# A change to a kernel

A Trainium2 kernel in raw Bass. Each change is traced through the code before it is run; then its result is given, and at the end why.

## The inputs

From the reference program:

~~~python
kernel_name = 'mk_lm_tower_d1_tok_ids1024_r4_bd65de'
~~~

The reference program's inputs, by name, type and shape:

~~~text
x: int32 [32, 128]
L0_tok_emb0: float32 [5000, 256]
L0_tok_emb1: float32 [10000, 64]
L0_tok_emb2: float32 [10000, 16]
L0_tok_emb3: float32 [7000, 4]
L0_tok_proj0: float32 [256, 256]
L0_tok_proj1: float32 [256, 64]
L0_tok_proj2: float32 [256, 16]
L0_tok_proj3: float32 [256, 4]
L0_attn_w1_w: float32 [256, 256]
L0_attn_w1_b: float32 [256]
L0_attn_v1_w: float32 [256, 256]
L0_attn_v1_b: float32 [256]
L0_attn_w2_w: float32 [256, 256]
L0_attn_w2_b: float32 [256]
L0_attn_conv_w: float32 [256, 1, 3]
L0_attn_A: float32 [256, 16]
L0_attn_B_ssm: float32 [256, 16]
L0_attn_C_ssm: float32 [256, 16]
L0_attn_D_ssm: float32 [256]
L0_ffn_t_emb: float32 [4, 256]
L0_ffn_sw1: float32 [256, 512]
L0_ffn_sb1: float32 [512]
L0_ffn_sw3: float32 [256, 512]
L0_ffn_sb3: float32 [512]
L0_ffn_sw2: float32 [512, 256]
L0_ffn_sb2: float32 [256]
L0_ffn_w1: float32 [8, 256, 256]
L0_ffn_b1: float32 [8, 256]
L0_ffn_w2: float32 [8, 256, 256]
L0_ffn_b2: float32 [8, 256]
~~~

## The kernel

This version passes the check below. Parts that the changes do not touch are left out, as marked.

~~~python
from contextlib import ExitStack
import concourse.bass as bass
from concourse import mybir
F32 = mybir.dt.float32
F32R = mybir.dt.float32r
F16 = mybir.dt.float16
I32 = mybir.dt.int32
ALU = mybir.AluOpType
ACT = mybir.ActivationFunctionType
AX_X = mybir.AxisListType.X
P = 128
BATCH, SEQ, D = 32, 128, 256
VOCAB = 32000
CAT = 384
KC = CAT // P
HALVES = D // P
RES = 8
GROUPS = BATCH * SEQ // (P * RES)
GTOK = P * RES
BLK = 512
STATES = 16
HS = 512
HR = 256
UNITS = 8
EMB_SCALE = float(D) ** 0.5
EPS = 1e-5
CH = 16
NQ = D // CH
TRIGHT, TLEFT = 4, 6
TRING = TRIGHT + TLEFT
YLEN = 256
PAIRS = CH // 2
HALF = SEQ // 2
C_W1B, C_V1B, C_CONV = 0, 2, 4
C_A, C_B, C_C, C_D = 10, 42, 74, 106
C_SB1, C_SB3, C_B1 = 108, 112, 116
NSMALL = 132
OLD, SHARED, NEW = range(3)
PLAN = [(OLD, 0, 0), (OLD, 1, 1), (SHARED, 0, 2), (SHARED, 1, 0), (SHARED, 2, 2), (SHARED, 3, 0), (NEW, 0, 2), (NEW, 1, 3)]
def slot_of(r):
    return 3 * r % RES
def tower(nc, ids, table, small, rows, w_a, w_b, w_e, kernel_rows, h_rows, out):
    ctx = ExitStack()
    with ctx:
        _tower(nc, ctx, ids, table, small, rows, w_a, w_b, w_e, kernel_rows, h_rows, out)
def _tower(nc, ctx, ids, table, small, rows, w_a, w_b, w_e, kernel_rows, h_rows, out):
    def sem(name):
        return ctx.enter_context(nc.semaphore(name))
    def sb(stack, name, shape, dt, side):
        return stack.enter_context(nc.sbuf_tensor(name, shape, dt, side=side))
    R, L = "right", "left"
# ... lines 52 to 56 left out
    w2_bias = bias_row[:, 0:1, :]
# ... lines 58 to 72 left out
    power = flat[:, 0:HALVES * STATES * SEQ].rearrange("p (s t) -> p s t", t=SEQ)
# ... lines 74 to 90 left out
    x_sil = sb(mem_a, "x_sil", [P, 4, 4, SEQ], F32, L)
    wv_hi = sb(mem_a, "wv_hi", [P, 2, HALVES, D], F32R, L)
    wv_lo = sb(mem_a, "wv_lo", [P, 2, HALVES, D], F32R, L)
    abar = sb(mem_a, "abar", [P, 7, HALVES * STATES], F32, L)
    k_row = sb(mem_a, "k_row", [P, YLEN, 2, 2], F16, L)
    mem_a.close()
    mem_t = ExitStack()
    toep_l = sb(mem_t, "toep_l", [P, TLEFT, PAIRS, SEQ, 2, 2], F16, L)
    mem_t.close()
    zc_hi = sb(ctx, "zc_hi", [P, GROUPS, HALVES, P], F32R, L)
    zc_lo = sb(ctx, "zc_lo", [P, GROUPS, HALVES, P], F32R, L)
    ex1_hi = sb(ctx, "ex1_hi", [P, 2, BLK], F32R, L)
    ex1_lo = sb(ctx, "ex1_lo", [P, 2, BLK], F32R, L)
    h_in = sb(ctx, "h_in", [P, 2, GROUPS, D], F32, L)
    sw_hi = sb(ctx, "sw_hi", [P, 6, BLK], F32R, L)
    sw_lo = sb(ctx, "sw_lo", [P, 6, BLK], F32R, L)
# ... lines 107 to 114 left out
    h2n = sb(ctx, "h2n", [P, 4, D], F32, R)
    h2nT_hi = sb(ctx, "h2nT_hi", [P, 2, HALVES, BLK], F32R, R)
    h2nT_lo = sb(ctx, "h2nT_lo", [P, 2, HALVES, BLK], F32R, R)
    hid_hi = sb(ctx, "hid_hi", [P, 4, BLK], F32R, R)
    hid_lo = sb(ctx, "hid_lo", [P, 4, BLK], F32R, R)
# ... lines 120 to 122 left out
    ps = [ctx.enter_context(nc.psum_tensor(f"ps{i}", [P, BLK], F32)) for i in range(8)]
    CATP, EMBP, HNP, XP, MM = ps[0:2], ps[2:4], ps[4], ps[5], ps[6:8]
    ids_in = sem("ids_in")
    vec_in = sem("vec_in")
    wa_in = sem("wa_in")
    rows_in = sem("rows_in")
    ident_step = sem("ident_step")
    half_set = sem("half_set")
    pad_zero = sem("pad_zero")
    row_zero = sem("row_zero")
    wa_hi = sem("wa_hi")
    wa_lo = sem("wa_lo")
    abar_done = sem("abar_done")
    k_step = sem("k_step")
    k_out = sem("k_out")
    bias_step = sem("bias_step")
    idx_copied = sem("idx_copied")
    cat_zero = sem("cat_zero")
# ... lines 141 to 148 left out
    aggr_done = sem("aggr_done")
    eps_done = sem("eps_done")
    rstd_done = sem("rstd_done")
    shift_done = sem("shift_done")
    hn_first = sem("hn_first")
# ... lines 154 to 165 left out
    x_lo_done = sem("x_lo_done")
    toep_in = [sem(f"toep_in{s}") for s in range(TRING)]
    ssm_done = sem("ssm_done")
    y_act = sem("y_act")
    y_dve = sem("y_dve")
# ... lines 171 to 177 left out
    ex_done = sem("ex_done")
    h_back = [sem(f"h_back{s}") for s in range(2)]
    h_biased = sem("h_biased")
    zc_hi_done = sem("zc_hi_done")
# ... lines 182 to 185 left out
    aggr2_done = sem("aggr2_done")
    eps2_done = sem("eps2_done")
    rstd2_done = sem("rstd2_done")
    h2n_done = sem("h2n_done")
    h2_biased = sem("h2_biased")
# ... lines 191 to 201 left out
    def f32(ap):
        return ap.bitcast(F32)
    def need(eng, signal, count, passed=None, value=1):
        if isinstance(count, int):
            if count > 0:
                eng.wait_ge(signal, count)
            return
        if passed is not None:
            eng.compute_val(count)
            eng.wait_ge(passed, value)
        eng.wait_ge(signal, count)
    def phase_a(i):
        def there(back):
            return 0 <= i - back < GROUPS if isinstance(i, int) else True
        out_ = []
        def add(name, back, index):
            if there(back):
                out_.append((name, i - back if back else i, index))
# ... lines 220 to 248 left out
    def need_hn(eng, i, r):
        if isinstance(i, int) and i <= 0:
            if i == 0:
                eng.wait_ge(hn_first, r + 1)
        else:
            need(eng, hn_done, RES * (i - 1) + r + 1)
    def run_phase_a(eng, tasks):
        def body(i):
            for name, group, index in phase_a(i):
                if name in tasks:
                    tasks[name](group, index)
        body(0)
        body(1)
        with eng.Fori(2, GROUPS) as i:
            body(i)
        body(GROUPS)
        body(GROUPS + 1)
    K_STEPS = 1 + 7 + 6 + 4 + 3
    BIAS_STEPS = 3 + 2 * RES
    def hn_bank():
        return HNP[:, :].rearrange("c (r h p) -> c h p r", r=2, h=HALVES)
    def hnT_at(t, i, pair):
        v = t[:, bass.ds(i & 1, 1), :, :].rearrange("c o h (p r) -> c (o h) p r", r=RES)
        return v[:, :, :, 2 * pair:2 * pair + 2]
    def x_bank():
        return XP[:, :].rearrange("u (b c) -> u b c", b=4)
    def x_at(t, i, u):
        k, half = u // 2, u % 2
        v = t[:, half * P:(half + 1) * P, :].rearrange("u c b -> u b c")
        return v[:, bass.ds(8 * i + 4 * k, 4), :]
    def toep(q):
        slot = q % TRING
        return toep_r[:, slot, :, :, :, :] if slot < TRIGHT else toep_l[:, slot - TRIGHT, :, :, :, :]
    def y_bank(q):
        return ps[q % 4][:, :].rearrange("t (c b) -> t c b", c=CH)
    def y_at(q):
        return y_sb[:, :, q * CH:(q + 1) * CH].rearrange("t b c -> t c b")
    def yt_bank(u):
        return ps[4 * (1 - u // 8) + u % 4]
    def tr2_bank(e, g):
        bank = ps[5 if isinstance(e, int) and e == 0 and g % 2 else 7]
        return bank[:, 0:D].rearrange("c (h p) -> c h p", h=HALVES)
    def w2_bank(e, g):
        return ps[(4, 5, 6, 4)[g] if isinstance(e, int) and e == 0 else 6]
    def z_cols(e, g):
        r = (3 * e) & (RES - 1)
        v = v_sb[:, :, g * GTOK:(g + 1) * GTOK].rearrange("c h (p r) -> c h r p", r=RES)
        return v[:, :, bass.ds(r, 1), :].rearrange("c h o p -> c h (o p)")
    free = o_sb[:, :, :, :].rearrange("p a g c -> p (a g c)")
    raws = [stage[:, 0, :], stage[:, 2:4, :], stage[:, 1, :]] + [free[:, n * BLK:(n + 1) * BLK] for n in range(4)]
# ... lines 299 to 302 left out
    sources = [w_b[:, 0, :], w_e[RES - 1]] + [w_b[:, n, :] for n in range(1, 7)] + [w_e[0]]
    LO_BY = (0, 1, 0, 0, 0, 0, 0, 0, 1)
    HI_ORDER = (0, 2, 1, 3, 4, 5, 6, 7, 8)
    PIECES = [(raws[n], his[n], los[n], piece_sem[n], 16, LO_BY[n], LO_BY[:n + 1].count(LO_BY[n]), sources[n])
              for n in range(9)]
    block = ctx.enter_context(nc.Block())
    @block.sync
    def _(sp):
        sp.dma_start(x_ids[:, :, :], ids.rearrange("(g p r) -> p g r", p=P, r=RES)).then_inc(ids_in, 16)
        sp.dma_start(vec[:, :], small).then_inc(vec_in, 16)
        sp.dma_start(raw_a[:, 0:KC * D], w_a[:, 0:KC * D]).then_inc(wa_in, 16)
        def h_store(i, r):
            need(sp, h_done, RES * i + r + 1, ids_in, 16)
            sp.dma_start(h_rows[slot_of(r), :, bass.ds(i, 1), :].rearrange("p o c -> p (o c)"),
                         h_ring[:, r % 4, :]).then_inc(h_stored[r % 4], 16)
        def toep_part(q, first, n, t):
            src = bass.AP(kernel_rows.tensor, q * PAIRS * 2 * YLEN + 2 * (first + t),
                          [[2, n], [2 * YLEN, PAIRS], [1, 2 * (SEQ - t)]])
            dst = toep(q)[first:first + n, :, t:, :, :].rearrange("p j t c w -> p j (t c w)").bitcast(F32)
            sp.dma_start(dst, src).then_inc(toep_in[q % TRING], 16)
        def toep_load(q):
            if q < TRING:
                toep_part(q, 0, P, 0)
            else:
                toep_part(q, 0, HALF, HALF)
                toep_part(q, HALF, HALF, 0)
        for r in range(RES):
            h_store(0, r)
            if r == 0:
                sp.dma_start(raw_a[:, KC * D:], w_a[:, KC * D:]).then_inc(wa_in, 16)
        sp.dma_start(bias_row[:, 0:1, :], bass.AP(rows.tensor, D, [[0, P], [D, 1], [1, D]])).then_inc(rows_in, 16)
        sp.dma_start(bias_e[:, :, :], bass.AP(rows.tensor, 2 * D, [[0, P], [D, RES], [1, D]])).then_inc(rows_in, 16)
        sp.wait_ge(k_step, K_STEPS)
        sp.dma_start(kernel_rows, k_row[:, :, :, :].rearrange("p n c w -> p (n c w)").bitcast(F32)).then_inc(k_out, 16)
        sp.wait_ge(k_out, 16)
        sp.wait_ge(wa_lo, 2)
        for r in range(RES):
            h_store(1, r)
            if r % 2:
                toep_load(r // 2)
        with sp.Fori(2, GROUPS) as i:
            for r in range(RES):
                h_store(i, r)
        sp.wait_ge(hn_turned, 4 * GROUPS)
        sp.wait_ge(catT_lo_done, RES * GROUPS)
        for s in range(4):
            sp.wait_ge(h_stored[s], 16 * 2 * GROUPS)
        for q in range(TRIGHT, NQ):
            if q == TRIGHT + 4:
                sp.wait_ge(mm_done, 8 * (GROUPS - 1))
            if q >= TRING:
                sp.wait_ge(ssm_done, q - TRING + 1)
            toep_load(q)
        def h_load(e, par):
            sp.dma_start(h_in[:, par, :, :],
                         h_rows[bass.ds(e, 1), :, :, :].rearrange("o p g c -> (o p) g c")).then_inc(h_back[par], 16)
        def store(e, par):
            need(sp, o_done, GROUPS * e + GROUPS, ids_in, 16)
            r = (3 * e) & (RES - 1)
            dst = out.rearrange("(g p r) c -> r p g c", p=P, r=RES)
            sp.dma_start(dst[bass.ds(r, 1), :, :, :].rearrange("o p g c -> (o p) g c"),
                         o_sb[:, par, :, :]).then_inc(stored[par], 16)
        def piece_in(n):
            raw, _, _, signal, _, _, _, src = PIECES[n]
            sp.dma_start(raw, src).then_inc(signal, 16)
        def piece_used(n):
            sp.wait_ge(w_lo_done[PIECES[n][5]], PIECES[n][6])
        piece_in(0)
        sp.wait_ge(bias_step, BIAS_STEPS)
        sp.dma_start(w2_bias, bass.AP(rows.tensor, 0, [[0, P], [D, 1], [1, D]])).then_inc(rows_in, 16)
        sp.wait_ge(ssm_done, TRING - 3)
        h_load(0, 0)
        piece_in(1)
        piece_in(2)
        h_load(1, 1)
        sp.wait_ge(ssm_done, NQ)
        for n in range(3, 7):
            piece_in(n)
        piece_used(0)
        piece_in(7)
        piece_used(1)
        piece_in(8)
        sp.wait_ge(h2_done, GROUPS)
        h_load(2, 0)
        store(0, 0)
        h_load(3, 1)
        with sp.Fori(0, 2) as i:
            store(2 * i + 1, 1)
            h_load(2 * i + 4, 0)
            store(2 * i + 2, 0)
            h_load(2 * i + 5, 1)
        store(RES - 3, 1)
        store(RES - 2, 0)
# ... lines 396 to 399 left out
    def _(pool):
# ... lines 401 to 403 left out
        nc.gpsimd.memset(cat[:, :, :], 0.0).then_inc(cat_zero, RES)
        def gather(i, r):
            n = RES * i + r + 1
            if not isinstance(i, int) or i:
                need(pool, catT_lo_done, n - RES, half_set)
                nc.gpsimd.memset(cat[:, r, :], 0.0).then_inc(cat_zero, 1)
            nc.gpsimd.tensor_copy(idx[:, r:r + 1], x_ids[:, bass.ds(i, 1), r:r + 1].rearrange("p o r -> p (o r)")
                                  ).then_inc(idx_copied, 1)
            need(pool, idx_copied, n, half_set)
            need(pool, cat_zero, n, half_set)
            pool.indirect_dma_start(cat[:, r, :], None, table,
                                    bass.IndirectOffsetOnAxis(ap=idx[:, r:r + 1], axis=0),
                                    bounds_check=VOCAB - 1, oob_is_err=False).then_inc(gathered[r], 16)
        def power_step(n, m, s_eps, s_rstd):
            need(pool, s_eps, n + 1, half_set)
            nc.gpsimd.tensor_tensor(rstd[:, m:m + 1], rstd[:, m:m + 1], minus_half[:, :], ALU.pow).then_inc(s_rstd, 1)
        def group(i, ahead):
            for r in range(RES):
                if r or not isinstance(i, int) or i:
                    power_step(RES * i + r - 1, (r - 1) % 4, eps_done, rstd_done)
                if ahead:
                    gather(i + 1, r)
        pool.wait_ge(ids_in, 16)
        gather(0, 0)
        pool.wait_ge(ident_step, 1)
        nc.gpsimd.affine_select(out=ident[:, :], in_=ident[:, :], compare_op=ALU.not_equal, fill=1.0, base=0,
                                pattern=[[-1, P]], channel_multiplier=1).then_inc(ident_step, 1)
        for r in range(1, RES):
            gather(0, r)
        group(0, True)
        with pool.Fori(1, GROUPS - 1) as i:
            group(i, True)
        group(GROUPS - 1, False)
        power_step(RES * GROUPS - 1, (RES - 1) % 4, eps_done, rstd_done)
        steps = 0
        def link(ins):
            nonlocal steps
            steps += 1
            ins.then_inc(bias_step, 1)
            pool.wait_ge(bias_step, steps)
        pool.wait_ge(rows_in, 32)
        link(nc.gpsimd.tensor_scalar(bias_e[:, :, :], bias_e[:, :, :], 0.25, None, ALU.mult))
        link(nc.gpsimd.tensor_scalar(bias_row[:, 0, :], bias_row[:, 0, :], 0.5, None, ALU.mult))
        link(nc.gpsimd.tensor_copy(bias_row[:, 1, :], bias_e[:, RES - 1, :]))
        for e in range(RES - 1, -1, -1):
            before = bias_e[:, e - 1, :] if e else bias_row[:, 1, :]
            link(nc.gpsimd.tensor_tensor(bias_e[:, e, :], bias_e[:, e, :], before, ALU.add))
            link(nc.gpsimd.tensor_tensor(bias_e[:, e, :], bias_e[:, e, :], bias_row[:, 0, :], ALU.add))
        assert steps == BIAS_STEPS
        def expert_in(n, par):
            x = (n + (RES - 1)) & (RES - 1)
            pool.dma_start(stage[:, 2 * par:2 * par + 2, :],
                           w_e[bass.ds(x, 1), :, :, :].rearrange("o p k n -> (o p) k n")).then_inc(ex_in[par], 16)
        def expert_split(n, par, times):
            to = 1 - par
            need(pool, ex_in[par], 16 * times - 16, half_set)
            nc.gpsimd.tensor_copy(ex_hi[to][:, :, :], stage[:, 2 * par:2 * par + 2, :]).then_inc(ex_hi_done, 1)
            need(pool, ex_hi_done, n - 1, half_set)
            nc.gpsimd.tensor_tensor(ex_lo[to][:, :, :], stage[:, 2 * par:2 * par + 2, :], f32(ex_hi[to][:, :, :]),
                                    ALU.subtract).then_inc(ex_done, 1)
            need(pool, ex_done, n - 1, half_set)
        def mixer_lo(e, g):
            need(pool, zc_hi_done, GROUPS * e + g + 1, half_set)
            nc.gpsimd.tensor_tensor(zc_lo[:, g, :, :], z_cols(e, g), f32(zc_hi[:, g, :, :]),
                                    ALU.subtract).then_inc(zc_lo_done, 1)
        def mixer_bias(e, par, g):
            need(pool, h2n_done, GROUPS * e + g + 1, half_set)
            at = h2_sb[:, par, g, :]
            nc.gpsimd.tensor_tensor(at, at, bias_e[:, bass.ds(e, 1), :].rearrange("p o c -> p (o c)"),
                                    ALU.add).then_inc(h2_biased, 1)
        def mixer(e, par):
            mixer_lo(e, 0)
            mixer_lo(e, 1)
            for g in range(GROUPS):
                power_step(GROUPS * e + g, g, eps2_done, rstd2_done)
                mixer_bias(e, par, g)
                if g + 2 < GROUPS:
                    mixer_lo(e, g + 2)
        def add_w2_bias(par, times):
            need(pool, h_back[par], 16 * times, half_set)
            at = h_in[:, par, :, :]
            nc.gpsimd.tensor_tensor(at, at, w2_bias[:, :, :].broadcast_to([P, GROUPS, D]), ALU.add).then_inc(h_biased, 1)
        def slot(e, par, times, load=True, bias=True):
            mixer(e + 1, 1 - par)
            if load:
                expert_in(e + 3, 1 - par)
            need(pool, l2_done, UNITS * e + 2, half_set)
            expert_split(e + 2, par, times)
            if bias:
                add_w2_bias(par, times)
        def piece_lo(n):
            src, hi, lo, _, _, _, _, _ = PIECES[n]
            pool.wait_ge(w_hi_done, HI_ORDER.index(n) + 1)
            nc.gpsimd.tensor_tensor(lo, src, f32(hi), ALU.subtract).then_inc(w_lo_done[1], 1)
        pool.wait_ge(rows_in, 48)
        add_w2_bias(0, 1)
        piece_lo(1)
        for g in range(GROUPS):
            mixer_lo(0, g)
        for g in range(GROUPS):
            power_step(g, g, eps2_done, rstd2_done)
        piece_lo(8)
        pool.wait_ge(w_lo_done[0], LO_BY.count(0))
        expert_in(2, 0)
        for g in range(GROUPS):
            mixer_bias(0, 0, g)
        add_w2_bias(1, 1)
        slot(0, 0, 2)
        with pool.Fori(0, 2) as i:
            slot(2 * i + 1, 1, i + 2)
            slot(2 * i + 2, 0, i + 3)
        slot(5, 1, 4)
        slot(6, 0, 5, load=False, bias=False)
    @block.scalar
    def _(act):
        act.wait_ge(vec_in, 16)
        nc.scalar.activation(abar[:, 0, :], vec[:, C_A:C_A + 32], ACT.Sigmoid).then_inc(abar_done, 1)
        act.wait_ge(half_set, 1)
        nc.scalar.activation(warm_out[:, 0:1], zero[:, :], ACT.Silu)
        act.wait_ge(wa_in, 16)
        nc.scalar.copy(proj_hi[:, :, :].rearrange("p k n -> p (k n)"), raw_a[:, 0:KC * D]).then_inc(wa_hi, 1)
        def cat_hi(i, r):
            n = RES * i + r
            need(act, cat_tr, n + 1)
            nc.scalar.copy(catT_hi[:, r % 2, :, :].rearrange("p k n -> p (k n)"), CATP[r % 2][:, 0:CAT]).then_inc(catT_hi_done, 1)
        def h_out(i, r):
            n = RES * i + r
            need(act, emb_done, n + 1)
            uses = 2 * i + r // 4
            need(act, h_stored[r % 4], 16 * uses)
            need_hn(act, i - 1 if r < 4 else i, (r - 4) % RES)
            nc.scalar.mul(h_ring[:, r % 4, :], EMBP[r % 2][:, 0:D], EMB_SCALE).then_inc(h_done, 1)
        def norm(i, r):
            if not isinstance(i, int) or i:
                return
            act.wait_ge(shift_done, r + 1)
            need(act, hn_turned, r // 2 - 1)
            nc.scalar.activation(hn[:, r % 4, :], h_ring[:, r % 4, :], ACT.Identity, bias=shift[:, r % 4:r % 4 + 1],
                                 scale=rstd[:, r % 4:r % 4 + 1]).then_inc(hn_first, 1)
            if r == 1:
                act.wait_ge(wa_in, 32)
                nc.scalar.copy(wv_hi[:, :, :, :].rearrange("p a k n -> p (a k n)"), raw_a[:, KC * D:]).then_inc(wa_hi, 1)
        def hn_hi(i, pair):
            need(act, hn_turned, 4 * i + pair + 1)
            nc.scalar.copy(hnT_at(hnT_hi, i, pair), hn_bank()).then_inc(hnT_hi_done, 1)
        def x_hi_part(i, u):
            need(act, x_turned, 4 * i + u + 1)
            nc.scalar.copy(x_at(x_hi, i, u), x_bank()).then_inc(x_hi_done, 1)
        def out_(i, g):
# ... lines 553 to 561 left out
            else:
                at = v_sb[:, half, bass.ds(i * GTOK + k * BLK, BLK)]
                nc.scalar.activation(at, MM[g % 2][:, :], ACT.Silu,
                                     bias=vec[:, C_V1B + half:C_V1B + half + 1]).then_inc(mm_evac, 1)
        def silu(i, g):
            need(act, conv_done, 4 * i + g + 1)
            nc.scalar.activation(x_sil[:, g, :, ::-1], x_mid[:, g % 2, :, :], ACT.Silu).then_inc(sil_done, 1)
        act.wait_ge(pad_zero, 1)
        run_phase_a(act, {"cat": cat_hi, "emb": h_out, "norm": norm, "hn": hn_hi, "x": x_hi_part, "out": out_, "silu": silu})
        def piece_hi(n):
            src, hi, _, signal, count, _, _, _ = PIECES[n]
            act.wait_ge(signal, count)
            nc.scalar.copy(hi, src).then_inc(w_hi_done, 1)
        after = {12: (0,), 14: (2,)}
        for q in range(0, NQ, 2):
            act.wait_ge(ssm_done, q + 1)
            nc.scalar.copy(y_at(q), y_bank(q)).then_inc(y_act, 1)
            for n in after.get(q, ()):
                piece_hi(n)
        nc.scalar.activation(warm_out[:, 1:2], zero[:, :], ACT.Gelu)
        act.wait_ge(ssm_done, NQ)
        piece_hi(1)
        def zc(e, g):
            n = GROUPS * e + g
            if isinstance(e, int) and e == 0:
                act.wait_ge(z_done, 8 + 2 * g + 2)
            need(act, w2_done, n - 3)
            nc.scalar.copy(zc_hi[:, g, :, :], z_cols(e, g)).then_inc(zc_hi_done, 1)
        def turn2_hi(e, par, g):
            need(act, tr2_done, GROUPS * e + g + 1)
            nc.scalar.copy(h2nT_hi[:, par, :, g * P:(g + 1) * P], tr2_bank(e, g)).then_inc(h2nT_hi_done, 1)
        def activate(e, n):
            kind, j, bank = PLAN[n]
            need(act, up_done, UNITS * e + n + 1)
            if kind == SHARED:
                nc.scalar.activation(act_out[:, n % 4, :], ps[bank][:, :], ACT.Silu,
                                     bias=vec[:, C_SB1 + j:C_SB1 + j + 1]).then_inc(act_done, 1)
            else:
                x = (e + (RES - 1)) & (RES - 1) if kind == OLD else e
                nc.scalar.activation(act_out[:, n % 4, :], ps[bank][:, :], ACT.Gelu,
                                     bias=vec[:, bass.ds(C_B1 + 2 * x + j, 1)]).then_inc(act_done, 1)
        def hidden_hi(e, n):
            kind, j, bank = PLAN[n]
            if kind == SHARED:
                need(act, gated, 4 * e + j + 1)
            else:
                need(act, act_done, UNITS * e + n + 1)
            nc.scalar.mul(hid_hi[:, n % 4, :], act_out[:, n % 4, :], 0.5 if kind == SHARED else 0.25).then_inc(hid_hi_done, 1)
        def slot(e, par, ahead, before):
            for n in range(UNITS):
                if ahead and 1 <= n <= 4:
                    zc(e + 1, n - 1)
                if ahead and n >= 5:
                    turn2_hi(e + 1, 1 - par, n - 5)
                activate(e, n)
                if n or before:
                    hidden_hi(*((e, n - 1) if n else (e - 1, UNITS - 1)))
            if ahead:
                turn2_hi(e + 1, 1 - par, GROUPS - 1)
# ... lines 621 to 626 left out
        piece_hi(8)
        slot(0, 0, True, False)
        with act.Fori(0, 3) as i:
            slot(2 * i + 1, 1, True, True)
            slot(2 * i + 2, 0, True, True)
        slot(RES - 1, 1, False, True)
        hidden_hi(RES - 1, UNITS - 1)
    @block.vector
    def _(dve):
        nc.vector.memset(x_pad[:, :, :, :], 0.0).then_inc(pad_zero, 1)
        nc.vector.memset(k_row[:, :, :, :].rearrange("p n c w -> p (n c w)").bitcast(F32), 0.0).then_inc(row_zero, 1)
        steps = 0
        def link(ins):
            nonlocal steps
            steps += 1
            ins.then_inc(k_step, 1)
            dve.wait_ge(k_step, steps)
        dve.wait_ge(vec_in, 16)
        for half in range(HALVES):
            nc.vector.tensor_tensor(mid_bias[:, half:half + 1], vec[:, C_W1B + half:C_W1B + half + 1],
                                    vec[:, C_CONV + 3 * half + 1:C_CONV + 3 * half + 2], ALU.mult)
        link(nc.vector.tensor_tensor(power[:, :, 0], vec[:, C_B:C_B + 32], vec[:, C_C:C_C + 32], ALU.mult))
        dve.wait_ge(abar_done, 1)
        def double(k):
            n = 1 << k
            by = abar[:, k, :].rearrange("p (s o) -> p s o", o=1).broadcast_to([P, HALVES * STATES, n])
            link(nc.vector.tensor_tensor(power[:, :, n:2 * n], power[:, :, 0:n], by, ALU.mult))
            if k < 6:
                link(nc.vector.tensor_tensor(abar[:, k + 1, :], abar[:, k, :], abar[:, k, :], ALU.mult))
        def wv_split():
            dve.wait_ge(wa_hi, 2)
            nc.vector.tensor_tensor(wv_lo[:, :, :, :].rearrange("p a k n -> p (a k n)"), raw_a[:, KC * D:],
                                    f32(wv_hi[:, :, :, :].rearrange("p a k n -> p (a k n)")), ALU.subtract).then_inc(wa_lo, 1)
        def sum_states(half, t):
            link(nc.vector.tensor_reduce(k_sum[:, half, t:t + HALF],
                                         power[:, half * STATES:(half + 1) * STATES, t:t + HALF].rearrange("p s t -> p t s"),
                                         AX_X, ALU.add))
        def rows_out():
            link(nc.vector.tensor_tensor(k_sum[:, :, 0], k_sum[:, :, 0], vec[:, C_D:C_D + 2], ALU.add))
            row_hi, row_lo = [k_row[:, SEQ - 1:2 * SEQ - 1, :, w].rearrange("p t c -> p c t") for w in range(2)]
            dve.wait_ge(row_zero, 1)
            link(nc.vector.tensor_copy(row_hi, k_sum[:, :, :]))
            link(nc.vector.tensor_tensor(row_lo, k_sum[:, :, :], row_hi, ALU.subtract))
            assert steps == K_STEPS
        for k in range(5):
            double(k)
        dve.wait_ge(wa_hi, 1)
        nc.vector.tensor_tensor(proj_lo[:, :, :].rearrange("p k n -> p (k n)"), raw_a[:, 0:KC * D],
                                f32(proj_hi[:, :, :].rearrange("p k n -> p (k n)")), ALU.subtract).then_inc(wa_lo, 1)
        beside = {0: lambda: (double(5), double(6)), 1: lambda: sum_states(0, 0), 2: lambda: sum_states(0, HALF),
                  3: wv_split, 4: lambda: sum_states(1, 0), 5: lambda: sum_states(1, HALF), 6: rows_out}
        def cat_lo(i, r):
            need(dve, catT_hi_done, RES * i + r + 1)
            nc.vector.tensor_tensor(catT_lo[:, r % 2, :, :].rearrange("p k n -> p (k n)"), CATP[r % 2][:, 0:CAT],
                                    f32(catT_hi[:, r % 2, :, :].rearrange("p k n -> p (k n)")),
                                    ALU.subtract).then_inc(catT_lo_done, 1)
        def bn_stats(src, m, s_stats):
            nc.vector.bn_stats(stat[:, m, :], src).then_inc(s_stats, 1)
        def bn_aggr(n, m, s_stats, s_aggr):
            need(dve, s_stats, n + 1, pad_zero)
            nc.vector.bn_aggr(mv[:, m, :], stat[:, m, :]).then_inc(s_aggr, 1)
        def add_eps(n, m, s_aggr, s_eps):
            need(dve, s_aggr, n + 1)
            nc.vector.tensor_scalar(rstd[:, m:m + 1], mv[:, m, 1:2], EPS, None, ALU.add).then_inc(s_eps, 1)
        def normalize(n, src, dst, m, s_rstd, s_out):
            need(dve, s_rstd, n + 1)
            nc.vector.tensor_scalar(dst, src, mv[:, m, 0:1], rstd[:, m:m + 1], ALU.subtract, ALU.mult).then_inc(s_out, 1)
        def stats(i, r):
            n = RES * i + r
            need(dve, h_done, n + 1, pad_zero)
            bn_stats(h_ring[:, r % 4, :], r % 4, stats_done)
        def aggr(i, r):
            bn_aggr(RES * i + r, r % 4, stats_done, aggr_done)
        def eps(i, r):
            add_eps(RES * i + r, r % 4, aggr_done, eps_done)
        def norm(i, r):
            n = RES * i + r
            m = r % 4
            if isinstance(i, int) and i == 0:
                dve.wait_ge(rstd_done, n + 1)
                nc.vector.scalar_tensor_tensor(shift[:, m:m + 1], mv[:, m, 0:1], -1.0, rstd[:, m:m + 1], ALU.mult,
                                               ALU.mult).then_inc(shift_done, 1)
                if n in beside:
                    beside[n]()
            else:
                normalize(n, h_ring[:, m, :], hn[:, m, :], m, rstd_done, hn_done)
        def hn_lo(i, pair):
            need(dve, hnT_hi_done, 4 * i + pair + 1)
            nc.vector.tensor_tensor(hnT_at(hnT_lo, i, pair), hn_bank(), f32(hnT_at(hnT_hi, i, pair)),
                                    ALU.subtract).then_inc(hnT_lo_done, 1)
        def x_lo_part(i, u):
            need(dve, x_hi_done, 4 * i + u + 1)
            nc.vector.tensor_tensor(x_at(x_lo, i, u), x_bank(), x_at(x_hi, i, u), ALU.subtract).then_inc(x_lo_done, 1)
        def conv_before(i, g):
            c = C_CONV + 3 * (g % 2)
            need(dve, mm_evac, 8 * i + g + 1)
            nc.vector.scalar_tensor_tensor(x_mid[:, g % 2, :, :], x_pad[:, g % 2, :, 0:SEQ], vec[:, c:c + 1],
                                           x_mid[:, g % 2, :, :], ALU.mult, ALU.add).then_inc(conv_left, 1)
        def conv_after(i, g):
            c = C_CONV + 3 * (g % 2)
            need(dve, conv_left, 4 * i + g + 1)
            nc.vector.scalar_tensor_tensor(x_mid[:, g % 2, :, :], x_pad[:, g % 2, :, 2:SEQ + 2], vec[:, c + 2:c + 3],
                                           x_mid[:, g % 2, :, :], ALU.mult, ALU.add).then_inc(conv_done, 1)
        run_phase_a(dve, {"cat": cat_lo, "stats": stats, "norm": norm, "aggr": aggr, "conv_left": conv_before, "eps": eps,
                            "conv_right": conv_after, "hn": hn_lo, "x": x_lo_part})
        def piece_lo(n):
            src, hi, lo, _, _, _, _, _ = PIECES[n]
            dve.wait_ge(w_hi_done, HI_ORDER.index(n) + 1)
            nc.vector.tensor_tensor(lo, src, f32(hi), ALU.subtract).then_inc(w_lo_done[0], 1)
        def z_part(u):
            half, k = u // 8, u % 8
            dve.wait_ge(yt_filled, u + 1)
            at = v_sb[:, half, k * BLK:(k + 1) * BLK]
            nc.vector.tensor_tensor(at, yt_bank(u)[:, :], at, ALU.mult).then_inc(z_done, 1)
        after = {13: (0,), 15: (2,)}
        for q in range(1, NQ, 2):
            dve.wait_ge(ssm_done, q + 1)
            nc.vector.tensor_copy(y_at(q), y_bank(q)).then_inc(y_dve, 1)
            if q > NQ // 2:
                z_part(q - NQ // 2 - 1)
                if q < NQ - 1:
                    z_part(q - NQ // 2)
            for n in after.get(q, ()):
                piece_lo(n)
        z_part(NQ // 2 - 1)
        def mixer_out(e, par, g):
            n = GROUPS * e + g
            need(dve, w2_done, n + 1)
            need(dve, h_biased, e + 1)
            if g == 0:
                need(dve, o_done, GROUPS * (e - 1))
            at = h2_sb[:, par, g, :]
            nc.vector.tensor_tensor(at, w2_bank(e, g)[:, 0:D], h_in[:, par, g, :], ALU.add).then_inc(h2_done, 1)
            need(dve, h2_done, n + 1, pad_zero)
            bn_stats(at, g, stats2_done)
        def mixer_stats(e, g):
            n = GROUPS * e + g
            bn_aggr(n, g, stats2_done, aggr2_done)
            add_eps(n, g, aggr2_done, eps2_done)
        def mixer_norm(e, par, g):
            normalize(GROUPS * e + g, h2_sb[:, par, g, :], h2n[:, g, :], g, rstd2_done, h2n_done)
        def turn2_lo(e, par, g):
            need(dve, h2nT_hi_done, GROUPS * e + g + 1)
            nc.vector.tensor_tensor(h2nT_lo[:, par, :, g * P:(g + 1) * P], tr2_bank(e, g),
                                    f32(h2nT_hi[:, par, :, g * P:(g + 1) * P]), ALU.subtract).then_inc(h2nT_lo_done, 1)
        def gate(e, n):
            kind, j, bank = PLAN[n]
            if kind == SHARED:
                need(dve, act_done, UNITS * e + n + 1)
                nc.vector.scalar_tensor_tensor(act_out[:, n % 4, :], ps[bank + 1][:, :], vec[:, C_SB3 + j:C_SB3 + j + 1],
                                               act_out[:, n % 4, :], ALU.add, ALU.mult).then_inc(gated, 1)
        def hidden_lo(e, n):
            kind, j, bank = PLAN[n]
            need(dve, hid_hi_done, UNITS * e + n + 1)
            nc.vector.scalar_tensor_tensor(hid_lo[:, n % 4, :], act_out[:, n % 4, :], 0.5 if kind == SHARED else 0.25,
                                           f32(hid_hi[:, n % 4, :]), ALU.mult, ALU.subtract).then_inc(hid_lo_done, 1)
        def finish(e, par, times):
            need(dve, l2_done, UNITS * e + UNITS)
            need(dve, h2_biased, GROUPS * e + GROUPS)
            need(dve, stored[par], times)
            for g in range(GROUPS):
                nc.vector.tensor_tensor(o_sb[:, par, g, :], ps[4 + g // 2][:, (g % 2) * D:(g % 2 + 1) * D],
                                        h2_sb[:, par, g, :], ALU.add).then_inc(o_done, 1)
        def slot(e, par, ahead, before, times=0):
            for n in range(UNITS):
                if n == 2 and before:
                    finish(e - 1, 1 - par, times)
                if ahead and 3 <= n <= 6:
                    mixer_norm(e + 1, 1 - par, n - 3)
                if ahead and 2 <= n <= 5:
                    mixer_out(e + 1, 1 - par, n - 2)
                    mixer_stats(e + 1, n - 2)
                if ahead and n >= 5:
                    turn2_lo(e + 1, 1 - par, n - 5)
                gate(e, n)
                if n or before:
                    hidden_lo(*((e, n - 1) if n else (e - 1, UNITS - 1)))
            if ahead:
                turn2_lo(e + 1, 1 - par, GROUPS - 1)
# ... lines 806 to 821 left out
        piece_lo(7)
        slot(0, 0, True, False)
        slot(1, 1, True, True)
        slot(2, 0, True, True)
        with dve.Fori(0, 2) as i:
            slot(2 * i + 3, 1, True, True, 16 * i + 16)
            slot(2 * i + 4, 0, True, True, 16 * i + 16)
        slot(RES - 1, 1, False, True, 16 * 3)
        hidden_lo(RES - 1, UNITS - 1)
        finish(RES - 1, 1, 16 * 3)
    @block.tensor
    def _(pe):
        def three(out_, hi, lo, rhs_hi, rhs_lo, start, stop, shared_bank=False):
            kw = {"skip_group_check": True} if shared_bank else {}
            nc.tensor.matmul(out_, hi, rhs_hi, start=start, stop=False, **kw)
            nc.tensor.matmul(out_, hi, rhs_lo, start=False, stop=False, **kw)
            return nc.tensor.matmul(out_, lo, rhs_hi, start=False, stop=stop, **kw)
        def cat_turn(i, r):
            need(pe, gathered[r], 16 * (i + 1))
            need(pe, catT_lo_done, RES * i + r - 1)
            for k in range(KC):
                last = nc.tensor.transpose(CATP[r % 2][:, k * P:(k + 1) * P], cat[:, r, k * P:(k + 1) * P], ident[:, :])
            last.then_inc(cat_tr, 1)
        def embed(i, r):
            n = RES * i + r
            need(pe, catT_lo_done, n + 1)
            need(pe, h_done, n - 1)
            if isinstance(i, int) and n == 0:
                pe.wait_ge(wa_lo, 1)
            for k in range(KC):
                last = three(EMBP[r % 2][:, 0:D], catT_hi[:, r % 2, k, :], catT_lo[:, r % 2, k, :],
                             proj_hi[:, k, :], proj_lo[:, k, :], k == 0, k == KC - 1)
            last.then_inc(emb_done, 1)
        def hn_turn(i, pair):
            need_hn(pe, i, 2 * pair + 1)
            need(pe, hnT_lo_done, 4 * i + pair)
            for r in range(2):
                for half in range(HALVES):
                    at = (r * HALVES + half) * P
                    last = nc.tensor.transpose(HNP[:, at:at + P], hn[:, (2 * pair + r) % 4, half * P:(half + 1) * P],
                                               ident[:, :])
            last.then_inc(hn_turned, 1)
        def x_turn(i, u):
            need(pe, sil_done, 4 * i + u + 1)
            need(pe, x_lo_done, 4 * i + u)
            for b in range(4):
                last = nc.tensor.transpose(XP[:, b * P:(b + 1) * P], x_sil[:, u, b, :], ident[:, :])
            last.then_inc(x_turned, 1)
        def project(i, g):
            which, k, half = g // 4, g % 4 // 2, g % 2
            need(pe, hnT_lo_done, 4 * i + 4)
            need(pe, mm_evac, 8 * i + g - 1)
            if isinstance(i, int) and i == 0 and g == 0:
                pe.wait_ge(wa_lo, 2)
            for kk in range(HALVES):
                x_parts = [t[:, bass.ds(i & 1, 1), kk, k * BLK:(k + 1) * BLK].rearrange("p o n -> p (o n)")
                           for t in (hnT_hi, hnT_lo)]
                last = three(MM[g % 2][:, :], wv_hi[:, which, kk, half * P:(half + 1) * P],
                             wv_lo[:, which, kk, half * P:(half + 1) * P], *x_parts, kk == 0, kk == HALVES - 1)
            last.then_inc(mm_done, 1)
        pe.wait_ge(ident_step, 2)
        run_phase_a(pe, {"cat": cat_turn, "emb": embed, "hn": hn_turn, "x": x_turn, "mm": project})
        def y_turn(u):
            half, k = u // 8, u % 8
            if k >= 4:
                pe.wait_ge(z_done, u - 3)
            for b in range(4):
                last = nc.tensor.transpose(yt_bank(u)[:, b * P:(b + 1) * P],
                                           y_sb[:, 4 * k + b, half * P:(half + 1) * P], ident[:, :])
            last.then_inc(yt_filled, 1)
        pe.wait_ge(x_lo_done, 16)
        pe.wait_ge(h_done, RES * GROUPS)
        for q in range(NQ):
            loads = q // TRING
            pe.wait_ge(toep_in[q % TRING], 16 * (1 + 2 * loads))
            if q >= 4:
                pe.wait_ge(y_dve if q % 2 else y_act, (q - 4) // 2 + 1)
            for j in range(CH):
# ... lines 900 to 904 left out
                last = nc.tensor.matmul(at, t_lo, x_hi[:, c, :], start=False, stop=True)
            last.then_inc(ssm_done, 1)
            if q >= NQ // 2:
                if q == NQ // 2:
                    pe.wait_ge(y_act, NQ // 4)
                    pe.wait_ge(y_dve, NQ // 4)
                y_turn(q - NQ // 2)
        def mixer_mm(e, g):
            n = GROUPS * e + g
            need(pe, zc_lo_done, n + 1)
            if isinstance(e, int) and e == 0:
                need(pe, h2_done, g - 2)
            else:
                need(pe, h2_done, n)
            for k in range(HALVES):
                last = three(w2_bank(e, g)[:, 0:D], zc_hi[:, g, k, :], zc_lo[:, g, k, :],
                             w2_hi[:, k, :], w2_lo[:, k, :], k == 0, k == HALVES - 1)
            last.then_inc(w2_done, 1)
        def mixer_turn(e, g):
            n = GROUPS * e + g
            need(pe, h2n_done, n + 1)
            if isinstance(e, int) and e == 0:
                need(pe, h2nT_lo_done, g - 1)
                need(pe, h2_done, 2)
            else:
                need(pe, h2nT_lo_done, n)
            for half in range(HALVES):
                last = nc.tensor.transpose(tr2_bank(e, g)[:, half, :], h2n[:, g, half * P:(half + 1) * P],
                                           ident[:, :])
            last.then_inc(tr2_done, 1)
        def free_banks(e, n):
            acts, gates = {0: (0, None), 1: (None, 0), 2: (0, None), 3: (2, None), 4: (3, 1), 5: (4, 2), 6: (5, None),
                           7: (None, 3)}[n]
            if acts is not None:
                need(pe, act_done, UNITS * e + acts)
            if gates is not None:
                need(pe, gated, 4 * e + gates)
# ... lines 942 to 976 left out
        def slot(e, par, ahead, before):
            need(pe, h2nT_lo_done, GROUPS * e + GROUPS)
            first_use = {0: (1,), 2: (5,), 6: (8,)} if isinstance(e, int) and e == 0 else {}
            for n in range(UNITS):
                for piece in first_use.get(n, ()):
                    pe.wait_ge(w_lo_done[PIECES[piece][5]], PIECES[piece][6])
                hidden(e, par, n)
                if ahead and n >= 4:
                    mixer_turn(e + 1, n - 4)
                if n >= 2:
                    second(e, par, n - 2)
                elif before:
                    second(e - 1, 1 - par, UNITS - 2 + n)
                if ahead and 1 <= n <= 4:
                    mixer_mm(e + 1, n - 1)
        pe.wait_ge(y_act, NQ // 2)
        pe.wait_ge(y_dve, NQ // 2)
        for u in range(8, 16):
            y_turn(u)
# ... lines 996 to 1007 left out
def kernel(**inputs):
# ... lines 1009 to 1013 left out
    def tiles(w):
        k, n = w.shape
        return np.ascontiguousarray(w.reshape(k // P, P, n).transpose(1, 0, 2).reshape(P, -1))
    def cols(v):
        v = v.reshape(-1, P, v.size // v.shape[0] if v.ndim > 1 else 1)
        return v.transpose(1, 0, 2).reshape(P, -1)
    def pairs(v):
        return v.reshape(P, -1)
# ... lines 1022 to 1033 left out
    rows = np.concatenate([a["L0_attn_w2_b"], a["L0_ffn_sb2"], a["L0_ffn_b2"].reshape(-1)])
# ... lines 1035 to 1041 left out
    args = [nc.dram_tensor(f"{k}_dram", v.shape, mb.dt.from_np(v.dtype), kind="ExternalInput").ap()
            for k, v in arrays.items()]
    scratch = nc.dram_tensor("kernel_rows_dram", (P, 2 * YLEN), F32, kind="Internal").ap()
    h_rows = nc.dram_tensor("h_rows_dram", (RES, P, GROUPS, D), F32, kind="Internal").ap()
    out = nc.dram_tensor("out_dram", (BATCH * SEQ, D), F32, kind="ExternalOutput").ap()
# ... lines 1047 to 1050 left out
~~~

## The check

Each version is built for the chip and then run in the instruction-level simulator with its race detector on. The run must end, and the outputs must be finite and agree with the reference within bounds. A version can fail by a data race, a semaphore race, a deadlock, NaN or inf, wrong values, a read of memory that it has not written, or a refusal by the build. The simulator fills memory that was never written with NaN and refuses most reads of bytes that still belong to an earlier tile.

## Change 1, to the kernel above

~~~diff
--- before.py
+++ after.py
@@ -263,7 +263,7 @@
             body(i)
         body(GROUPS)
         body(GROUPS + 1)
-    K_STEPS = 1 + 7 + 6 + 4 + 3
+    K_STEPS = 1 + 8 + 6 + 4 + 3
     BIAS_STEPS = 3 + 2 * RES
     def hn_bank():
         return HNP[:, :].rearrange("c (r h p) -> c h p r", r=2, h=HALVES)
@@ -315,6 +315,9 @@
             need(sp, h_done, RES * i + r + 1, ids_in, 16)
             sp.dma_start(h_rows[slot_of(r), :, bass.ds(i, 1), :].rearrange("p o c -> p (o c)"),
                          h_ring[:, r % 4, :]).then_inc(h_stored[r % 4], 16)
+        def h_load(e, par):
+            sp.dma_start(h_in[:, par, :, :],
+                         h_rows[bass.ds(e, 1), :, :, :].rearrange("o p g c -> (o p) g c")).then_inc(h_back[par], 16)
         def toep_part(q, first, n, t):
             src = bass.AP(kernel_rows.tensor, q * PAIRS * 2 * YLEN + 2 * (first + t),
                           [[2, n], [2 * YLEN, PAIRS], [1, 2 * (SEQ - t)]])
@@ -332,14 +335,15 @@
                 sp.dma_start(raw_a[:, KC * D:], w_a[:, KC * D:]).then_inc(wa_in, 16)
         sp.dma_start(bias_row[:, 0:1, :], bass.AP(rows.tensor, D, [[0, P], [D, 1], [1, D]])).then_inc(rows_in, 16)
         sp.dma_start(bias_e[:, :, :], bass.AP(rows.tensor, 2 * D, [[0, P], [D, RES], [1, D]])).then_inc(rows_in, 16)
-        sp.wait_ge(k_step, K_STEPS)
-        sp.dma_start(kernel_rows, k_row[:, :, :, :].rearrange("p n c w -> p (n c w)").bitcast(F32)).then_inc(k_out, 16)
-        sp.wait_ge(k_out, 16)
-        sp.wait_ge(wa_lo, 2)
         for r in range(RES):
             h_store(1, r)
-            if r % 2:
-                toep_load(r // 2)
+            if r == 1:
+                sp.wait_ge(k_step, K_STEPS)
+                sp.dma_start(kernel_rows, k_row[:, :, :, :].rearrange("p n c w -> p (n c w)").bitcast(F32)).then_inc(k_out, 16)
+                sp.wait_ge(k_out, 16)
+                sp.wait_ge(wa_lo, 2)
+            if r >= RES - TRIGHT:
+                toep_load(r - RES + TRIGHT)
         with sp.Fori(2, GROUPS) as i:
             for r in range(RES):
                 h_store(i, r)
@@ -352,10 +356,13 @@
                 sp.wait_ge(mm_done, 8 * (GROUPS - 1))
             if q >= TRING:
                 sp.wait_ge(ssm_done, q - TRING + 1)
+            if q == NQ - 1:
+                sp.wait_ge(ssm_done, TRING - 3)
+                h_load(0, 0)
+                sp.wait_ge(bias_step, BIAS_STEPS)
+                sp.dma_start(w2_bias, bass.AP(rows.tensor, 0, [[0, P], [D, 1], [1, D]])).then_inc(rows_in, 16)
+                h_load(1, 1)
             toep_load(q)
-        def h_load(e, par):
-            sp.dma_start(h_in[:, par, :, :],
-                         h_rows[bass.ds(e, 1), :, :, :].rearrange("o p g c -> (o p) g c")).then_inc(h_back[par], 16)
         def store(e, par):
             need(sp, o_done, GROUPS * e + GROUPS, ids_in, 16)
             r = (3 * e) & (RES - 1)
@@ -368,13 +375,8 @@
         def piece_used(n):
             sp.wait_ge(w_lo_done[PIECES[n][5]], PIECES[n][6])
         piece_in(0)
-        sp.wait_ge(bias_step, BIAS_STEPS)
-        sp.dma_start(w2_bias, bass.AP(rows.tensor, 0, [[0, P], [D, 1], [1, D]])).then_inc(rows_in, 16)
-        sp.wait_ge(ssm_done, TRING - 3)
-        h_load(0, 0)
         piece_in(1)
         piece_in(2)
-        h_load(1, 1)
         sp.wait_ge(ssm_done, NQ)
         for n in range(3, 7):
             piece_in(n)
@@ -423,14 +425,20 @@
                     power_step(RES * i + r - 1, (r - 1) % 4, eps_done, rstd_done)
                 if ahead:
                     gather(i + 1, r)
+        def first_group():
+            for r in range(RES):
+                if r:
+                    power_step(r - 1, (r - 1) % 4, eps_done, rstd_done)
+                for n in {0: (5,), 1: (6,), 2: (7,), 3: (8,), 4: (9,), 5: (10, 11), 6: (12, 13), 7: (14, 15)}[r]:
+                    gather(n // RES, n % RES)
         pool.wait_ge(ids_in, 16)
         gather(0, 0)
         pool.wait_ge(ident_step, 1)
         nc.gpsimd.affine_select(out=ident[:, :], in_=ident[:, :], compare_op=ALU.not_equal, fill=1.0, base=0,
                                 pattern=[[-1, P]], channel_multiplier=1).then_inc(ident_step, 1)
-        for r in range(1, RES):
+        for r in range(1, 5):
             gather(0, r)
-        group(0, True)
+        first_group()
         with pool.Fori(1, GROUPS - 1) as i:
             group(i, True)
         group(GROUPS - 1, False)
@@ -471,6 +479,17 @@
             at = h2_sb[:, par, g, :]
             nc.gpsimd.tensor_tensor(at, at, bias_e[:, bass.ds(e, 1), :].rearrange("p o c -> p (o c)"),
                                     ALU.add).then_inc(h2_biased, 1)
+        def mixer_1():
+            for g in range(2):
+                mixer_lo(1, g)
+                mixer_bias(0, 0, g)
+            for g in range(GROUPS):
+                power_step(GROUPS + g, g, eps2_done, rstd2_done)
+                if g < 2:
+                    mixer_bias(0, 0, g + 2)
+                    mixer_lo(1, g + 2)
+            for g in range(GROUPS):
+                mixer_bias(1, 1, g)
         def mixer(e, par):
             mixer_lo(e, 0)
             mixer_lo(e, 1)
@@ -484,7 +503,10 @@
             at = h_in[:, par, :, :]
             nc.gpsimd.tensor_tensor(at, at, w2_bias[:, :, :].broadcast_to([P, GROUPS, D]), ALU.add).then_inc(h_biased, 1)
         def slot(e, par, times, load=True, bias=True):
-            mixer(e + 1, 1 - par)
+            if isinstance(e, int) and e == 0:
+                mixer_1()
+            else:
+                mixer(e + 1, 1 - par)
             if load:
                 expert_in(e + 3, 1 - par)
             need(pool, l2_done, UNITS * e + 2, half_set)
@@ -497,6 +519,7 @@
             nc.gpsimd.tensor_tensor(lo, src, f32(hi), ALU.subtract).then_inc(w_lo_done[1], 1)
         pool.wait_ge(rows_in, 48)
         add_w2_bias(0, 1)
+        add_w2_bias(1, 1)
         piece_lo(1)
         for g in range(GROUPS):
             mixer_lo(0, g)
@@ -505,9 +528,6 @@
         piece_lo(8)
         pool.wait_ge(w_lo_done[0], LO_BY.count(0))
         expert_in(2, 0)
-        for g in range(GROUPS):
-            mixer_bias(0, 0, g)
-        add_w2_bias(1, 1)
         slot(0, 0, 2)
         with pool.Fori(0, 2) as i:
             slot(2 * i + 1, 1, i + 2)
@@ -647,10 +667,11 @@
                                     vec[:, C_CONV + 3 * half + 1:C_CONV + 3 * half + 2], ALU.mult)
         link(nc.vector.tensor_tensor(power[:, :, 0], vec[:, C_B:C_B + 32], vec[:, C_C:C_C + 32], ALU.mult))
         dve.wait_ge(abar_done, 1)
-        def double(k):
+        def double(k, first=0, n_states=HALVES * STATES):
             n = 1 << k
-            by = abar[:, k, :].rearrange("p (s o) -> p s o", o=1).broadcast_to([P, HALVES * STATES, n])
-            link(nc.vector.tensor_tensor(power[:, :, n:2 * n], power[:, :, 0:n], by, ALU.mult))
+            at = slice(first, first + n_states)
+            by = abar[:, k, at].rearrange("p (s o) -> p s o", o=1).broadcast_to([P, n_states, n])
+            link(nc.vector.tensor_tensor(power[:, at, n:2 * n], power[:, at, 0:n], by, ALU.mult))
             if k < 6:
                 link(nc.vector.tensor_tensor(abar[:, k + 1, :], abar[:, k, :], abar[:, k, :], ALU.mult))
         def wv_split():
@@ -673,8 +694,9 @@
         dve.wait_ge(wa_hi, 1)
         nc.vector.tensor_tensor(proj_lo[:, :, :].rearrange("p k n -> p (k n)"), raw_a[:, 0:KC * D],
                                 f32(proj_hi[:, :, :].rearrange("p k n -> p (k n)")), ALU.subtract).then_inc(wa_lo, 1)
-        beside = {0: lambda: (double(5), double(6)), 1: lambda: sum_states(0, 0), 2: lambda: sum_states(0, HALF),
-                  3: wv_split, 4: lambda: sum_states(1, 0), 5: lambda: sum_states(1, HALF), 6: rows_out}
+        beside = {0: lambda: double(5), 1: lambda: double(6, 0, STATES), 2: lambda: double(6, STATES, STATES),
+                  3: lambda: sum_states(0, 0), 4: wv_split, 5: lambda: sum_states(0, HALF),
+                  6: lambda: sum_states(1, 0), 7: lambda: sum_states(1, HALF), 8: rows_out}
         def cat_lo(i, r):
             need(dve, catT_hi_done, RES * i + r + 1)
             nc.vector.tensor_tensor(catT_lo[:, r % 2, :, :].rearrange("p k n -> p (k n)"), CATP[r % 2][:, 0:CAT],
@@ -706,10 +728,10 @@
                 dve.wait_ge(rstd_done, n + 1)
                 nc.vector.scalar_tensor_tensor(shift[:, m:m + 1], mv[:, m, 0:1], -1.0, rstd[:, m:m + 1], ALU.mult,
                                                ALU.mult).then_inc(shift_done, 1)
-                if n in beside:
-                    beside[n]()
             else:
                 normalize(n, h_ring[:, m, :], hn[:, m, :], m, rstd_done, hn_done)
+            if isinstance(i, int) and n in beside:
+                beside[n]()
         def hn_lo(i, pair):
             need(dve, hnT_hi_done, 4 * i + pair + 1)
             nc.vector.tensor_tensor(hnT_at(hnT_lo, i, pair), hn_bank(), f32(hnT_at(hnT_hi, i, pair)),
~~~

### Trace

**Step 1. Hunks in order.**
- `K_STEPS`: 21 becomes 22; it is waited on by SP and asserted in `rows_out`.
- `h_load` is defined earlier. The `kernel_rows` store and its waits (`k_step`, `k_out`, `wa_lo`) move from before `h_store(1, 0)` to after `h_store(1, 1)`. Toeplitz loads 0..3 move to r = 4..7.
- At q = 15, before `toep_load(15)`: both first `h_load`s, the `bias_step` wait and the `w2_bias` DMA. They leave the place after `piece_in(0)`, and `h_load(1, 1)` the one after `piece_in(2)`.
- Pool: `first_group` replaces `group(0, True)`, and five gathers instead of eight precede it.
- Pool: `mixer_1` replaces `mixer(1, 1)` and absorbs `mixer_bias(0, 0, g)`. `add_w2_bias(1, 1)` moves earlier.
- DVE: `double` takes a state range. `beside` is spread over n = 0..8 and is also called for integer groups above 0.

**Step 2. Count of `k_step`.** Links: 1 for `power[:, :, 0]`. `double(0..4)` gives 5 doubles and 5 abar squares. `double(5)` gives 1 and 1. Two `double(6, ...)` give 2, and no square, since `k < 6` is false. The sums give 4 and `rows_out` 3. The total is 1 + 8 + 6 + 4 + 3 = 22, so the assertion holds.

**Step 3. Values of `power`.** `double(5)` fills times 32:64 for all 32 states and makes `abar[:, 6, :]`. `double(6, 0, 16)` fills 64:128 of states 0..15, and the next call states 16..31. `sum_states(0, 0)` at n = 3 and `sum_states(0, HALF)` at n = 5 read states 0..15. `sum_states(1, ...)` at 6 and 7 read states 16..31. Each link waits for its own count, so every read follows its write. The slices `abar[:, k, at]` and `[P, 16, 64]` agree in shape.

**Step 4. Is `rows_out` emitted, and can SP wait on it?** It hangs on `norm(1, 0)` with an integer group. `phase_a` is partly left out. The ring gives evidence: `h_out(1, 4)` runs `need_hn(act, 1, 0)`, which waits `hn_done >= 1`, the increment of `normalize` for (1, 0). That norm therefore must be reachable before slot 0 of `h_ring` is rewritten, which points to the integer `body(1)`; the hidden list itself cannot be quoted.
SP stalls after `h_store(1, 1)`. ACT can then do `h_out(1, 4)` and `h_out(1, 5)`, whose `h_stored[0]` and `h_stored[1]` counts of 48 are fed by issued stores. `h_out(1, 6)` needs `h_stored[2] >= 48` from `h_store(1, 2)`, behind the stall. DVE's `norm(1, 0)` cannot depend on anything after `h_out(1, 4)` on ACT, because `h_out(1, 4)` itself waits for it. `rows_out` follows it directly and waits only on `row_zero` and its own links. No cycle.

**Step 5. `wa_lo`.** `wv_split` moves from n = 3 to n = 4 and waits `wa_hi >= 2`, raised in ACT's `norm(0, 1)` after `wa_in >= 32`; that DMA is issued after `h_store(0, 0)`. Order of increments is still `proj_lo`, then `wv_lo`. SP waits `wa_lo, 2` and `k_out, 16` before `toep_load(0)` at r = 4, so `raw_a` and the kernel rows are finished. Loads q = 0..3 are all issued: r - 8 + 4 = 0, 1, 2, 3. The next loop starts at `TRIGHT`.

**Step 6. Does holding `power` and `k_sum` longer hit an alias?** Their backing buffers stand in left-out lines. The reads now end at `norm(0, 7)` for `power` and `norm(1, 0)` for `k_sum`. Which later write could meet them is not printed; this remains a small open risk and supports no finding.

**Step 7. Pool gathers: can a power step wait on a gather behind it?** Order: gathers 0..5, power 0, gather 6, power 1, 7, power 2, 8, power 3, 9, power 4, 10 and 11, power 5, 12 and 13, power 6, 14 and 15, then power 7 in the loop. The danger is DVE reaching `cat_lo(m)` before `eps(n)` while gather m is behind power n.
`catT_hi` has two slots, so `cat_turn(n + 6)` must come after `embed(n + 4)`, whose slot the next copy overwrites: `cat_hi` waits only for `cat_tr`. ACT, DVE and PE walk the same `phase_a` list, so ACT has `h_out(n + 4)` before `cat_hi(n + 6)`. `h_out(n + 4)` waits for norm n, and so for power n. Hence only gathers up to n + 5 can be required before power n. Available: 5, 6, 7, 8, 9, 11, 13, 15 for n = 0..7. The required ones are 5, 6, 7, 8, 9, 10, 11, 12. The bound is met, exactly for the first five.

**Step 8. Gather counts.** n//8 and n%8 give (0,5), (0,6), (0,7), (1,0) .. (1,7), in order and each once. `idx_copied` and `cat_zero` counts rise by program order. For (1,0) the wait is `catT_lo_done >= 1`, for (1,7) it is 8; each covers the readers of the cat slot being cleared. `idx` column r is rewritten only after the same wait, which implies its gather was consumed. The loop's `group(1, True)` begins with power 7, as before.

**Step 9. `h_in` at q = 15.** From the left base: `zc_hi` and `zc_lo` take 8192 bytes, `ex1` hi and lo 8192, so `h_in` is 16384..24576. A `toep_l` slot is 8 * 128 * 4 * 2 = 8192 bytes, so `h_in` is its slot 2, ring slot 6. That slot holds q = 6 only, since q = 16 does not exist. `sp.wait_ge(ssm_done, TRING - 3)` is 7, meaning q = 0..6 complete; it stands before both loads. `h_rows` was fully stored by the four `h_stored` waits above the loop.

**Step 10. Could `toep_load(15)` deadlock?** It now sits behind `bias_step >= 19`. Pool's bias chain needs `rows_in >= 32`, both DMAs issued earlier, and the phase A power steps. Nothing there waits on `ssm_done`. The `w2_bias` DMA overwrites `bias_row[:, 0]` only after all its readers have finished, and is the only one that takes `rows_in` to 48.

**Step 11. `add_w2_bias(1, 1)` earlier.** It waits `h_back[1] >= 16`, from `h_load(1, 1)`, issued without any later Pool work. `rows_in >= 48` covers `w2_bias`. `h_biased` then reads 1, 2, and slot 0 adds the third, for e = 2. `mixer_out(0)` and `mixer_out(1)` wait 1 and 2, and the increments come from one engine in that order. The two adds touch disjoint halves of `h_in`. The reload `h_load(3, 1)` follows `store(0, 0)`, so after `finish(0)`, which follows `mixer_out(1, ...)` on DVE.

**Step 12. `mixer_1`.** Sequence: lo(1,0), bias(0,0), lo(1,1), bias(0,1), power 4, bias(0,2), lo(1,2), power 5, bias(0,3), lo(1,3), power 6, power 7, bias(1,0..3). `finish(0)` waits `h2_biased >= 4`: the first four increments are all e = 0. `finish(1)` waits 8. Power 4 needs `mixer_mm(1, 0)`, which needs `zc_lo_done` 5, given already. Power 6 needs lo(1,2) and power 7 needs lo(1,3), both ahead of them. `zc(1, g)` waits `w2_done >= g + 1`, so `zc_lo` slot g is free. `zc(1, 0)` depends on `up_done` and the turned rows, never on `h2_biased`. bias(1, g) waits `h2n_done >= 5 + g`, reached once power 4..7 are out; `normalize` has by then read that row.

**Step 13. Weighing.** No step ends in a fault. The riskiest new access is the pair of `h_load`s into memory of a live Toeplitz ring, closed by `sp.wait_ge(ssm_done, TRING - 3)`. The riskiest ordering is `first_group`, where the lead of five gathers just meets the bound. The hidden `phase_a` order and the backing of `power` and `k_sum` keep some doubt, chiefly towards a deadlock or a race. The forecast is a pass.

Verdict before the run: it passes the check (chance of passing: 85 in 100).

### Result

The version passed the check.

## Why change 1 passed

A near version deadlocked:

~~~text
DeadlockException: Deadlock detected!
simulate(): machine quiescent with 18 timeline(s) still parked — deadlock:
  core 0 I-1078: parked on SemWait { wait: SyncWait { sync_type: semaphore, id: 137, ant_name: Some("shift_done"), wait_mode: sem_ge_imm, wait_value: Some(1), wait_reg: None }, receive_overhead_ns: 8 }
  core 0 I-2020: parked on SemWait { wait: SyncWait { sync_type: semaphore, id: 136, ant_name: Some("rstd_done"), wait_mode: sem_ge_imm, wait_value: Some(1), wait_reg: None }, receive_overhead_ns: 7 }
[cut]
~~~

From that version to this one:

~~~diff
--- before.py
+++ after.py
@@ -424,9 +424,12 @@
                 if r or not isinstance(i, int) or i:
                     power_step(RES * i + r - 1, (r - 1) % 4, eps_done, rstd_done)
-                if isinstance(i, int) and i == 0 and r + FIRST < RES:
-                    gather(0, r + FIRST)
                 if ahead:
                     gather(i + 1, r)
-        FIRST = 5
+        def first_group():
+            for r in range(RES):
+                if r:
+                    power_step(r - 1, (r - 1) % 4, eps_done, rstd_done)
+                for n in {0: (5,), 1: (6,), 2: (7,), 3: (8,), 4: (9,), 5: (10, 11), 6: (12, 13), 7: (14, 15)}[r]:
+                    gather(n // RES, n % RES)
         pool.wait_ge(ids_in, 16)
         gather(0, 0)
@@ -434,7 +437,7 @@
         nc.gpsimd.affine_select(out=ident[:, :], in_=ident[:, :], compare_op=ALU.not_equal, fill=1.0, base=0,
                                 pattern=[[-1, P]], channel_multiplier=1).then_inc(ident_step, 1)
-        for r in range(1, FIRST):
+        for r in range(1, 5):
             gather(0, r)
-        group(0, True)
+        first_group()
         with pool.Fori(1, GROUPS - 1) as i:
             group(i, True)
~~~

The easiest place to break is `gather`, because it waits on counts derived from its own index. It sets `n = RES * i + r + 1`, increments `idx_copied` once, then runs `need(pool, idx_copied, n, half_set)`. Such a wait is met only if gathers are issued in ascending order, since Pool itself supplies every increment.

`first_group` keeps that order. Gathers 0 to 4 precede it and its table gives 5, 6, 7, 8, 9, then 10 to 15. Gather (1, 0) therefore makes the ninth copy and waits for 9.

The near version issued `gather(0, r + FIRST)` and then `gather(i + 1, r)` in the same trip. At r = 0 the copies were five from before, one for (0, 5) and one for (1, 0), seven in all, while (1, 0) waits for 9. The missing increments are behind that wait on the same queue. `cat_zero` was no obstacle: 8 from the first memset plus 1 gives 9.

`power_step(0, ...)` is reached only at r = 1, so `rstd_done` stays 0. The message shows this: one instruction is parked on `rstd_done` at 1 and another on `shift_done` at 1, which DVE raises only after `rstd_done`. The printed part shows no `idx_copied` wait, so that link comes from the code. The deciding rule also comes from the code.

On a chip. No chip run of this version is shown, and a pass in the simulator leaves that open.

The trace in hindsight. The forecast was right. Step 8 decided it: it lists the gathers "in order and each once" and ties `idx_copied` and `cat_zero` to program order, which is what the near version broke. It does not compare a copy count with a wait value, 9 against 9 at (1, 0). The recount agrees on 22 links, the bound of gathers up to n + 5 before power n, 8192 bytes per Toeplitz slot, `h_in` on ring slot 6, and `bias_step` 19.

Steps 4 and 7 lean on the left-out `phase_a` order. Step 6 left the backing of `power` and `k_sum` open, and step 12 touches hidden tensor code. The result settles these doubts for the simulator's run and race detector only.

To carry over. When instructions that wait on an index-derived count of their own engine's increments are reordered, recount the increments already issued at each wait, especially where two index sequences are interleaved in one loop.
